# A change to a kernel

A Trainium2 kernel in raw Bass. Each change is traced through the code before it is run; then its result is given, and at the end why.

## The kernel

This version passes the check below. Parts that the changes do not touch are left out, as marked.

~~~python
from contextlib import ExitStack
import concourse.bass as bass
from concourse import mybir
ALU = mybir.AluOpType
ACT = mybir.ActivationFunctionType
AX = mybir.AxisListType
F32 = mybir.dt.float32
F16 = mybir.dt.float16
U32 = mybir.dt.uint32
P = 128
HEADS = 16
DH = 64
# ... lines 13 to 15 left out
PROB_BITS = 14
WF_BITS = 13
FLOOR = 1e-15
def flamingo_layer(nc, x, ctx_in, g_xattn, g_ffn, wq, wk, wv, wo, bo, ffn_w, ffn_b, logits, u, out):
    B, SQ, D = x.shape
    _, J, CD = ctx_in.shape
    ID = HEADS * DH
    HJ = HEADS * J
    NOPS = ffn_w.shape[0]
    KT = D // P
    CT = CD // P
    HP = ID // P
    BJ = B * J
    NQ = SQ // P
    NC = -(-HJ // P)
    PW = 2 * J
    BODY = (NC - 1) * P
    TAIL = HJ - BODY
    TH = TAIL // 2
    LOW = NC * P
    KEYS = 2 * NC * P
# ... lines 37 to 39 left out
    BANKS = [(h, min(h + HB, HEADS)) for h in range(0, HEADS, HB)]
# ... lines 41 to 44 left out
    with ExitStack() as stack:
        def sb(name, shape, dt=F32):
            return stack.enter_context(nc.sbuf_tensor(name, shape, dt))
        def sem(name):
            return stack.enter_context(nc.semaphore(name))
        class Carve:
            def __init__(self, base):
                self.base, self.at = base, 0
            def take(self, words):
                self.at += words
                return self.base[:, self.at - words:self.at]
        A_WORDS = B * HJ
        SLOT_WORDS = B * KEYS // 2
        assert HP * D <= A_WORDS
        fold_area = sb("fold_area", [P, (KT - 1) * SLOT_WORDS + A_WORDS])
        def folded(k):
            return fold_area[:, k * SLOT_WORDS:k * SLOT_WORDS + A_WORDS].bitcast(F16).rearrange("p (s b n) -> p s b n", s=2, b=B)
        a_split = [folded(k) for k in range(KT)]
# ... lines 63 to 75 stand in the diff
        slots = [slot(t) for t in range(KT)]
        vw_area = sb("vw_area", [P, KT * SLOT_WORDS])
        vw = vw_area[:, :].bitcast(F16).rearrange("p (t b c n) -> p t b c n", t=KT, b=B, n=P)
        c = Carve(vw_area)
        wv_raw = c.take(CT * ID).rearrange("p (k n) -> p k n", k=CT)
        ctx_raw = c.take(B * CD)[0:J, :].rearrange("p (b n) -> p b n", b=B)
        assert c.at <= SLOT_WORDS
        c.at = SLOT_WORDS
        wf_raw = c.take(KT * D).rearrange("p (k n) -> p k n", k=KT)
        c.at = 2 * SLOT_WORDS
        wk_raw = c.take(CT * ID).rearrange("p (k n) -> p k n", k=CT)
        ctxT = c.take(CT * BJ).rearrange("p (k n) -> p k n", k=CT)
        v_stage = [c.take(2 * BJ).rearrange("p (e n) -> p e n", e=2)]
        assert c.at <= 3 * SLOT_WORDS
        c.at = 3 * SLOT_WORDS
        wq_raw = c.take(KT * ID).rearrange("p (k n) -> p k n", k=KT)
        v_stage.append(c.take(2 * BJ).rearrange("p (e n) -> p e n", e=2))
        assert c.at <= 4 * SLOT_WORDS
        early = sb("early", [P, 8 * D])
        c = Carve(early)
        xs = c.take(D).bitcast(F16).rearrange("p (s n) -> p s n", s=2)
# ... lines 97 to 107 stand in the diff
        kT = c.take(HP * BJ).rearrange("p (h n) -> p h n", h=HP)
        wqT = c.take(HP * D).rearrange("p (h n) -> p h n", h=HP)
        c = Carve(late)
        x2s = c.take(D).bitcast(F16).rearrange("p (s n) -> p s n", s=2)
        probs = c.take(HJ)
        ps = c.take(KEYS // 2).bitcast(F16)
        pT = c.take(KEYS // 2).bitcast(F16).rearrange("p (c n) -> p c n", n=P)
# ... lines 115 to 123 left out
        VV, WO, KK, WQ, WF = range(5)
        FROM = [0, 6, 9, 14, 17]
        PARTS = [5, 2, 4, 2, 1]
        amax, top, pow2, rcp = red[:, 20:25], red[:, 25:30], red[:, 30:35], red[:, 35:40]
        scale_v, scale_q, scale_f, back_o = red[:, 40:41], red[:, 41:42], red[:, 42:43], red[:, 43:44]
# ... lines 129 to 136 left out
        bn1, mv1, rstd1, ve1 = stats[:, 0:6], stats[:, 6:8], stats[:, 8:9], stats[:, 9:10]
        bn2, mv2, rstd2, ve2 = stats[:, 12:18], stats[:, 18:20], stats[:, 20:21], stats[:, 21:22]
        mx, sums = stats[:, 24:40], stats[:, 40:56]
# ... lines 140 to 148 stand in the diff
        v_done, v_copied, v_scaled, v_scaled_end = sem("v_done"), sem("v_copied"), sem("v_scaled"), sem("v_scaled_end")
        k_done, k_copied = sem("k_done"), sem("k_copied")
# ... lines 151 to 157 stand in the diff
        v_staged, v_stage_hi, v_stage_lo = sem("v_staged"), sem("v_stage_hi"), sem("v_stage_lo")
        k_staged, k_stage_hi, k_stage_lo = sem("k_staged"), sem("k_stage_hi"), sem("k_stage_lo")
        vw_turned = [sem(f"vw_turned{t}") for t in range(KT)]
        pick_step, idx_ready, gate_ready = sem("pick_step"), sem("idx_ready"), sem("gate_ready")
        exp_scale_ready, o_scale_ready, f_scale_ready, bias_ready = (
            sem("exp_scale_ready"), sem("o_scale_ready"), sem("f_scale_ready"), sem("bias_ready"))
        x_loaded = [sem(f"x_loaded{r}") for r in range(B)]
        turn_due = sem("turn_due")
        out_stored = [sem(f"out_stored{r}") for r in range(2)]
        x_stats, x_var, ve1_ready, x_rstd, xn_ready, res_ready = (
            sem("x_stats"), sem("x_var"), sem("ve1_ready"), sem("x_rstd"), sem("xn_ready"), sem("res_ready"))
        x_hi, x_lo, xT_turned = sem("x_hi"), sem("x_lo"), sem("xT_turned")
        s_done, mx_ready, shifted, exp_done = sem("s_done"), sem("mx_ready"), sem("shifted"), sem("exp_done")
        sum_ready, rsum_ready, p_ready, p_hi, p_lo, pT_turned, pad_zeroed = (
            sem("sum_ready"), sem("rsum_ready"), sem("p_ready"), sem("p_hi"), sem("p_lo"), sem("pT_turned"), sem("pad_zeroed"))
        p_tail, pT_parts = sem("p_tail"), [sem(f"pT_part{i}") for i in range(3)]
        o_done, x2_ready, x2_stats, x2_var, ve2_ready, x2_rstd, x2n_ready, x2b_ready = (
            sem("o_done"), sem("x2_ready"), sem("x2_stats"), sem("x2_var"), sem("ve2_ready"), sem("x2_rstd"), sem("x2n_ready"), sem("x2b_ready"))
        x2_hi, x2_lo, x2T_turned, x2T_high, f_done, out_ready = (
            sem("x2_hi"), sem("x2_lo"), sem("x2T_turned"), sem("x2T_high"), sem("f_done"), sem("out_ready"))
# ... lines 178 to 190 left out
        def is_first(q, b):
            return isinstance(q, int) and (q, b) == (0, 0)
# ... lines 193 to 210 left out
        def steps(eng, step):
            for n in range(FIRST):
                step(*tile(0, 0, n))
            with eng.Fori(FIRST // B, FIRST // B + LOOPS) as q:
                for n in range(B):
                    step(*tile(q, FIRST % B, n))
            for n in range(FIRST + LOOPS * B, NT + 3):
                step(*tile(0, 0, n))
# ... lines 219 to 237 stand in the diff
            return pair_at(value_place(u))
        def key_bank(v):
            return pair_at(key_place(v))
        def query_bank(n):
            return pair_at(query_place(n))
# ... lines 243 to 261 stand in the diff
            return stage.rearrange("p e (b j) -> p e b j", b=B)
        def pair_of_heads(cols):
            return cols.rearrange("p b (e j) -> p e b j", e=2)
        def one_bank(first, e, start, stop):
            return banks[:, first + e, 0:BJ].rearrange("p (b j) -> p b j", b=B)[:, :, start:stop]
        LAST_LOWS = [(0, 0, BODY - (HP - 1) * PW, LOW), (0, BODY - (HP - 1) * PW, J, TAIL),
                     (1, 0, BODY + TH - (HJ - J), TAIL), (1, BODY + TH - (HJ - J), J, LOW + TAIL - TH)]
        def low(lo, value, scale, hi):
# ... lines 270 to 279 stand in the diff
            for n in range(2):
                cols = slice(n * ID // 2, (n + 1) * ID // 2)
                sp.dma_start(wk_raw[:, :, cols], wk.rearrange("(k p) n -> p k n", p=P)[:, :, cols]).then_inc(wk_loaded[n], 16)
            sp.wait_ge(idx_ready, 1)
            op = sp.value_load(pick_idx[0:1, 0:1], min_val=0, max_val=NOPS - 1)
            sp.dma_start(wf_raw, ffn_w[bass.ds(op, 1), :, :].rearrange("o (k p) n -> p (o k) n", p=P)).then_inc(wf_loaded, 16)
# ... lines 286 to 293 stand in the diff
            def turn_x(q1, b1):
                due(x_lo, nth(q1, b1) + 1)
                if positive(q1, b1, 2):
# ... lines 297 to 299 left out
            def load_x(ql, bl):
                sp.wait_ge(res_ready, nth(ql, bl) - 3)
                sp.dma_start(xin[:, bl, :], x[bl, bass.ds(ql * P, P), :]).then_inc(x_loaded[bl], 16)
            def turn_values(t, start=0, stop=B):
                sp.wait_ge(pads_set, KT)
                sp.wait_ge(vwT_tail, t + 1)
                sp.wait_ge(vwT_lo, lows_after((t + 1) * HP - 1))
                sp.wait_ge(v_stage_lo, staged_before((t + 1) * HP))
                if t == 0:
                    sp.wait_ge(v_done, HP)
                    sp.wait_ge(ctxT_done, B)
                if t == 1:
                    sp.wait_ge(parts_ready[WF], 1)
                if t >= 2:
                    sp.wait_ge(v_stage_lo, staged_before(UNITS))
                    sp.wait_ge(k_done, HP)
                if t == 3:
# ... lines 317 to 333 stand in the diff
                q3, b3 = tile(q, b, -3)
                ql, bl = tile(q, b, 3)
                def store():
                    store_at(q3, b3)
                def store_at(q3, b3):
                    sp.wait_ge(out_ready, nth(q3, b3) + 1)
                    sp.dma_start(out[b3, bass.ds(q3 * P, P), :], outb[:, b3 % 2, :]).then_inc(out_stored[b3 % 2], 16)
# ... lines 341 to 363 left out
                if valid(q):
# ... lines 365 to 370 left out
                    for piece in early:
                        for s, half_ready in enumerate((p_hi, p_lo)):
                            due(half_ready, pieces_done(q, b, piece))
                            sp.dma_start_transpose(turned[:, s * NC:s * NC + EARLY, :],
                                                   ps[:, s * LOW:s * LOW + EARLY * P]).then_inc(pT_parts[s], 16)
                    due(p_tail, nth(q, b) + 1)
                    if early:
                        sp.dma_start_transpose(turned[:, EARLY:NC, :], ps[:, EARLY * P:LOW]).then_inc(pT_parts[2], 16)
# ... lines 379 to 384 stand in the diff
            for r in range(2):
                sp.wait_ge(out_stored[r], 16 * (NT // 2))
        @block.gpsimd
        def _(pool):
# ... lines 389 to 392 left out
            pool.dma_start(gate_in[:, 0:1], g_xattn.rearrange("(a n) -> a n", a=1).to_broadcast([P, 1])).then_inc(gates_loaded, 16)
            pool.dma_start(gate_in[:, 1:2], g_ffn.rearrange("(a n) -> a n", a=1).to_broadcast([P, 1])).then_inc(gates_loaded, 16)
# ... lines 395 to 403 left out
            def residual(q1, b1):
                if positive(q1, b1, 4):
                    pool.wait_ge(out_ready, nth(q1, b1) - 3)
                nc.gpsimd.tensor_tensor(res[:, b1, :], xin[:, b1, :], bias[:, 0, :], ALU.add).then_inc(res_ready, 1)
# ... lines 408 to 414 stand in the diff
                nc.gpsimd.tensor_copy(hi, value).then_inc(v_stage_hi, 1)
# ... lines 416 to 424 stand in the diff
                pool.wait_ge(k_staged, n + 1)
                nc.gpsimd.tensor_copy(hi, value).then_inc(k_stage_hi, 1)
                pool.wait_ge(k_stage_hi, n + 1)
                nc.gpsimd.tensor_tensor(lo, value, hi, ALU.subtract).then_inc(k_stage_lo, 1)
            for n in range(staged_before(UNITS)):
                staged_value(n)
# ... lines 431 to 437 stand in the diff
            def weights_low():
                pool.wait_ge(wf_hi, 1)
                for k in range(KT):
                    nc.gpsimd.tensor_tensor(wf_split[:, 1, k, :], wf_again[:, k, :], wf_split[:, 0, k, :], ALU.subtract).then_inc(wf_lo, 1)
                pool.wait_ge(wf_lo, KT)
            def step(q, b):
# ... lines 444 to 462 left out
                if valid(q2):
                    pool.wait_ge(x2_lo if is_last(q2, b2) else x2n_ready, nth(q2, b2) + 1)
                    nc.gpsimd.tensor_tensor(res[:, b2, :], res[:, b2, :], bias[:, 1, :], ALU.add).then_inc(x2b_ready, 1)
# ... lines 466 to 472 stand in the diff
                               banks[:, b, 0:CT * J].rearrange("p (k n) -> p k n", k=CT)).then_inc(ctxT_copied, 1)
            act.wait_ge(small_loaded, 32)
            act.wait_ge(pick_step, 2)
# ... lines 476 to 480 left out
            nc.scalar.activation(pick[0:1, 48:56], pick[0:1, 40:48], ACT.Ln, scale=-1.0).then_inc(pick_step, 1)
            act.wait_ge(gates_loaded, 32)
            nc.scalar.activation(gates, gate_in, ACT.Tanh).then_inc(gate_ready, 1)
            def x_high(q1, b1):
                act.wait_ge(xn_ready, nth(q1, b1) + 1)
                if positive(q1, b1, 1):
                    act.wait_ge(xT_turned, nth(q1, b1, 16))
                nc.scalar.activation(xs[:, 0, :], xn, ACT.Copy, scale=2.0 ** XN_BITS).then_inc(x_hi, 1)
            for h0, h1 in V_GROUPS:
                act.wait_ge(v_done, h1)
                nc.scalar.copy(vT[:, h0:h1, :], banks[:, h0:h1, 0:BJ]).then_inc(v_copied, 1)
            def copy_k(h):
                act.wait_ge(k_done, h + 2)
# ... lines 494 to 500 stand in the diff
            copy_k(0)
            def value_high(t, h):
                u = t * HP + h
                act.wait_ge(vwT_done, 2 * (u + 1))
                if staged(u):
                    n = staged_before(u)
                    if n >= 2:
                        act.wait_ge(v_stage_lo, n - 1)
                    nc.scalar.copy(v_stage[n % 2], banks[:, value_bank(u):value_bank(u) + 2, 0:BJ]).then_inc(v_staged, 1)
                else:
                    nc.scalar.copy(pair_of_heads(slots[t][:, :, h * PW:(h + 1) * PW]), pair_banks(value_bank(u))).then_inc(vwT_hi, 1)
            for t in range(KT):
# ... lines 513 to 546 stand in the diff
            def step(q, b):
                q1, b1 = tile(q, b, 1)
                q2, b2 = tile(q, b, -2)
                if valid(q2):
# ... lines 551 to 553 left out
                    nc.scalar.activation(x2s[:, 0, :], x2n, ACT.Copy, scale=2.0 ** XN_BITS).then_inc(x2_hi, 1)
# ... lines 555 to 559 left out
                if valid(q):
# ... lines 561 to 565 left out
                    act.wait_ge(p_hi, pieces_done(q, b, last))
# ... lines 567 to 580 left out
            def exponentials(q, b, k):
                cols = slice(BANKS[k][0] * J, BANKS[k][1] * J)
                act.wait_ge(shifted, nth(q, b, NB) + k + 1)
                nc.scalar.activation(probs[:, cols], probs[:, cols], ACT.Exp, scale=exp_scale).then_inc(exp_done, 1)
            def probs_high(q, b, piece):
                h0, h1 = heads_of(piece)
# ... lines 587 to 594 left out
                nc.scalar.activation(ps[:, h0 * J:h1 * J], probs[:, h0 * J:h1 * J], ACT.Copy,
                                     scale=2.0 ** PROB_BITS).then_inc(p_hi, 1)
            steps(act, step)
        @block.vector
        def _(dve):
# ... lines 600 to 617 left out
            def power_of_two(m, bank, at=0):
                dve.wait_ge(amax_spread[m], 1)
                nc.vector.reduce_max(top[:, m:m + 1], banks[:, bank, at:at + P], AX.X).then_inc(pow_step[m], 1)
                dve.wait_ge(pow_step[m], 1)
                nc.vector.tensor_scalar(pow2[:, m:m + 1].bitcast(U32), top[:, m:m + 1].bitcast(U32), 0x7F800000, None,
                                        ALU.bitwise_and).then_inc(pow_step[m], 1)
                dve.wait_ge(pow_step[m], 2)
                nc.vector.reciprocal(rcp[:, m:m + 1], pow2[:, m:m + 1]).then_inc(pow_step[m], 1)
# ... lines 626 to 630 left out
            def x_normalized(q1, b1):
                dve.wait_ge(x_rstd, nth(q1, b1) + 1)
                nc.vector.tensor_scalar(xn, xin[:, b1, :], mv1[:, 0:1], rstd1, ALU.subtract, ALU.mult).then_inc(xn_ready, 1)
            def x_low(q1, b1):
                dve.wait_ge(x_hi, nth(q1, b1) + 1)
                low(xs[:, 1, :], xn, 2.0 ** XN_BITS, xs[:, 0, :]).then_inc(x_lo, 1)
# ... lines 637 to 657 left out
            nc.vector.scalar_tensor_tensor(out=scale_v, in0=rcp[:, VV:VV + 1], scalar=2.0 ** FOLD_BITS, in1=rcp[:, WO:WO + 1],
                                           op0=ALU.mult, op1=ALU.mult).then_inc(scale_v_ready, 1)
            dve.wait_ge(scale_v_ready, 1)
            for h0, h1 in ((0, 1), (1, 2), (2, 5)):
                nc.vector.tensor_scalar(vT[:, h0:h1, :], vT[:, h0:h1, :], scale_v, None, ALU.mult).then_inc(v_scaled, 1)
            def value_low(t, h):
# ... lines 664 to 667 left out
                dve.wait_ge(vwT_hi, highs_after(u))
                if h < HP - 1:
                    cols = slice(h * PW, (h + 1) * PW)
                    nc.vector.tensor_tensor(pair_of_heads(slots[t][:, :, LOW + h * PW:LOW + (h + 1) * PW]), pair_banks(first),
                                            pair_of_heads(slots[t][:, :, cols]), ALU.subtract).then_inc(vwT_lo, 1)
                else:
                    for e, start, stop, beyond in LAST_LOWS:
                        key = (HEADS - 2 + e) * J
                        nc.vector.tensor_tensor(slots[t][:, :, key + beyond + start:key + beyond + stop], one_bank(first, e, start, stop),
                                                slots[t][:, :, key + start:key + stop], ALU.subtract).then_inc(vwT_lo, 1)
            for t in range(KT):
# ... lines 679 to 739 stand in the diff
                                           in1=pow2[:, WQ:WQ + 1], op0=ALU.mult, op1=ALU.mult).then_inc(exp_scale_ready, 1)
            nc.vector.scalar_tensor_tensor(out=back_o, in0=pow2[:, VV:VV + 1], scalar=back * 2.0 ** -PROB_BITS,
                                           in1=pow2[:, WO:WO + 1], op0=ALU.mult, op1=ALU.mult).then_inc(o_scale_ready, 1)
            dve.wait_ge(gate_ready, 1)
            nc.vector.scalar_tensor_tensor(out=f_scale, in0=pow2[:, WF:WF + 1], scalar=2.0 ** (-WF_BITS - XN_BITS),
                                           in1=gates[:, 1:2], op0=ALU.mult, op1=ALU.mult).then_inc(f_scale_ready, 1)
            dve.wait_ge(o_scale_ready, 1)
            nc.vector.tensor_tensor(o_scale, back_o, gates[:, 0:1], ALU.mult).then_inc(o_scale_ready, 1)
# ... lines 748 to 750 left out
            def step(q, b):
# ... lines 752 to 755 left out
                def maxima(k):
                    h0, h1 = BANKS[k]
                    dve.wait_ge(s_done, nth(q, b, NB) + k + 1)
                    nc.vector.reduce_max(mx[:, h0:h1], by_head(s_ps[b % 2][:, k, 0:(h1 - h0) * J]), AX.X).then_inc(mx_ready, 1)
                def shift(k):
                    h0, h1 = BANKS[k]
# ... lines 762 to 764 left out
                def softmax(piece):
                    h0, h1 = heads_of(piece)
# ... lines 767 to 775 left out
                def probs_low(piece):
                    h0, h1 = heads_of(piece)
# ... lines 778 to 852 left out
        def _(pe):
            def split_products(ps, lhs, rhs, first, last):
                for n, (l, r) in enumerate(((0, 0), (0, 1), (1, 0))):
                    mm = nc.tensor.matmul(ps, lhs(l), rhs(r), start=first and n == 0, stop=last and n == 2)
                return mm
            def spread(m, bank, at=0):
                pe.wait_ge(amax_ready[m], 1)
                nc.tensor.transpose(banks[:, bank, at:at + P], amax[:, m:m + 1].to_broadcast([P, P]), ident[:, :]).then_inc(amax_spread[m], 1)
            def keep_running(count):
                for _ in range(count):
# ... lines 863 to 878 stand in the diff
                for k in range(CT):
                    mm = nc.tensor.matmul(banks[:, h, 0:BJ], wv_raw[:, k, h * P:(h + 1) * P], ctxT[:, k, :],
                                          start=k == 0, stop=k == CT - 1)
                mm.then_inc(v_done, 1)
            def keys_of(h):
                if h % (HP // 2) == 0:
                    pe.wait_ge(wk_loaded[h // (HP // 2)], 16)
                for k in range(CT):
                    mm = nc.tensor.matmul(banks[:, k_bank(h), 0:BJ], wk_raw[:, k, h * P:(h + 1) * P], ctxT[:, k, :],
                                          start=k == 0, stop=k == CT - 1)
                mm.then_inc(k_done, 1)
            pe.wait_ge(v_copied, 3)
            keys_of(0)
# ... lines 892 to 897 stand in the diff
                for h in (2 * n, 2 * n + 1):
                    for k in range(KT):
                        mm = nc.tensor.transpose(banks[:, query_bank(n) + h % 2, k * P:(k + 1) * P],
                                                 wq_raw[:, k, h * P:(h + 1) * P], ident[:, :])
                    mm.then_inc(wqT_done, 1)
            def value_bank_free(u):
                if staged(u):
                    pe.wait_ge(v_staged, staged_before(u) + 1)
                else:
                    pe.wait_ge(vwT_lo, lows_after(u))
# ... lines 908 to 936 stand in the diff
                    nc.tensor.matmul(banks[:, first + e, 0:BJ], weights[rows, h, t * P:(t + 1) * P], data[rows, h, :],
                                     start=True, stop=True).then_inc(done, 1)
            for t in range(KT):
                for h in range(HP):
                    u = t * HP + h
                    taken_before(value_place(u))
                    if u < 3:
                        pe.wait_ge(v_scaled, u + 1)
                    if u == 0:
                        pe.wait_ge(pow_step[WO], 1)
                    if u == 1:
                        pe.wait_ge(pow_step[VV], 1)
                    if u == 3:
                        pe.wait_ge(k_copied, 1)
# ... lines 951 to 988 stand in the diff
                    if positive(q, b, 2):
                        pe.wait_ge(shifted, nth(q, b, len(BANKS)) + n + 1 - 2 * len(BANKS))
                    elif is_first(q, b):
# ... lines 992 to 1076 left out
~~~

## The check

Each version is built for the chip and then run in the instruction-level simulator with its race detector on. The run must end, and the outputs must be finite and agree with the reference within bounds. A version can fail by a data race, a semaphore race, a deadlock, NaN or inf, wrong values, a read of memory that it has not written, or a refusal by the build. The simulator fills memory that was never written with NaN and refuses most reads of bytes that still belong to an earlier tile. The race detector takes semaphore waits and drains, with what follows from them, as order. Queue order serves between TensorE's matmuls and transposes, except in the row-tile case below; on another engine it does not order a compute instruction's write after an earlier compute instruction's read, whatever the distance. It also counts as data races, when nothing orders them, two engines on one PSUM bank and 32-partition quadrant, reads included; two matmuls from different row tiles of one tiling mode into one bank and quadrant; and two Pool instructions in which different Q7 cores both read or both write the same 16 partitions, the cores being counted from each operand's start partition. A wait on an engine's compute instruction covers its earlier compute instructions. Most reads of SBUF or PSUM bytes last written under another tensor's name are refused, padding included.

## Change 1, to the kernel above

~~~diff
--- before.py
+++ after.py
@@ -63,13 +63,14 @@
         wo_raw = fold_area[:, (KT - 1) * SLOT_WORDS:(KT - 1) * SLOT_WORDS + HP * D].rearrange("p (h n) -> p h n", h=HP)
         last_slot = sb("last_slot", [P, SLOT_WORDS])
         c = Carve(last_slot)
+        bias = c.take(2 * D).rearrange("p (k n) -> p k n", k=2)
         res = c.take(4 * D).rearrange("p (r n) -> p r n", r=4)
         outb = c.take(2 * D).rearrange("p (r n) -> p r n", r=2)
-        bias = c.take(2 * D).rearrange("p (k n) -> p k n", k=2)
         x2T = c.take(D).bitcast(F16).rearrange("p (s k n) -> p s k n", s=2, k=KT)
         x2n = c.take(D)
         assert c.at <= SLOT_WORDS
-        wf_again = last_slot[:, 2 * D:6 * D].rearrange("p (k n) -> p k n", k=KT)
+        assert 2 * D <= KEYS // 2
+        wf_again = last_slot[:, 4 * D:8 * D].rearrange("p (k n) -> p k n", k=KT)
         def slot(t):
             words = last_slot[:, :] if t == KT - 1 else fold_area[:, t * SLOT_WORDS:(t + 1) * SLOT_WORDS]
             return words.bitcast(F16).rearrange("p (b n) -> p b n", b=B)
@@ -97,11 +98,11 @@
         xin = c.take(4 * D).rearrange("p (r n) -> p r n", r=4)
         xT = c.take(2 * D).bitcast(F16).rearrange("p (r s k n) -> p r s k n", r=2, s=2, k=KT)
         xn = c.take(D)
+        c.at = 2 * D
+        vT = c.take(HP * BJ).rearrange("p (h n) -> p h n", h=HP)
+        assert c.at <= 7 * D
         c.at = 3 * D
-        vT = c.take(HP * BJ).rearrange("p (h n) -> p h n", h=HP)
-        assert c.at <= 8 * D
-        c.at = 3 * D
-        k_stage = c.take(2 * BJ).rearrange("p (e n) -> p e n", e=2)
+        k_stage = [c.take(2 * BJ).rearrange("p (e n) -> p e n", e=2), v_stage[1]]
         assert c.at <= 5 * D
         late = sb("late", [P, HP * D + HP * BJ])
         c = Carve(late)
@@ -140,9 +141,11 @@
         banks = stack.enter_context(nc.psum_tensor("banks", [P, 8, 512], F32))
         s_ps = [banks[:, 0:3, :], banks[:, 5:8, :]]
         o_ps, f_ps = banks[:, 3, :], banks[:, 4, :]
-        ctx_loaded, wf_loaded, small_loaded, gates_loaded, bias_loaded, wf_reloaded = (
-            sem("ctx_loaded"), sem("wf_loaded"), sem("small_loaded"), sem("gates_loaded"), sem("bias_loaded"), sem("wf_reloaded"))
-        wv_loaded, wo_loaded, wq_loaded, wk_loaded = ([sem(f"{w}_loaded{n}") for n in range(2)] for w in ("wv", "wo", "wq", "wk"))
+        wf_loaded, small_loaded, gates_loaded, bias_loaded, wf_reloaded = (
+            sem("wf_loaded"), sem("small_loaded"), sem("gates_loaded"), sem("bias_loaded"), sem("wf_reloaded"))
+        wo_loaded, wq_loaded, wk_loaded = ([sem(f"{w}_loaded{n}") for n in range(2)] for w in ("wo", "wq", "wk"))
+        ctx_loaded = [sem(f"ctx_loaded{b}") for b in range(B)]
+        wv_loaded = [sem(f"wv_loaded{n}") for n in range(3)]
         ident_zero, ident_ready, floor_set, consts_set, pads_set = (
             sem("ident_zero"), sem("ident_ready"), sem("floor_set"), sem("consts_set"), sem("pads_set"))
         ctxT_done, ctxT_copied = sem("ctxT_done"), sem("ctxT_copied")
@@ -151,7 +154,7 @@
         parts_ready, amax_ready, amax_spread, pow_step = (
             [sem(f"{w}{m}") for m in range(5)] for w in ("parts_ready", "amax_ready", "amax_spread", "pow_step"))
         scale_v_ready, scale_q_ready, scale_f_ready = sem("scale_v_ready"), sem("scale_q_ready"), sem("scale_f_ready")
-        wqT_done, wqT_copied, k_scaled = sem("wqT_done"), sem("wqT_copied"), [sem(f"k_scaled{n}") for n in range(2)]
+        wqT_done, wqT_copied = sem("wqT_done"), sem("wqT_copied")
         wf_scaled, wf_hi, wf_lo = sem("wf_scaled"), sem("wf_hi"), sem("wf_lo")
         a_done, a_hi, a_lo = sem("a_done"), sem("a_hi"), sem("a_lo")
         vwT_done, vwT_hi, vwT_tail, vwT_lo = sem("vwT_done"), sem("vwT_hi"), sem("vwT_tail"), sem("vwT_lo")
@@ -219,19 +222,24 @@
         UNITS = KT * HP
         ROUND = [0, 4, 6, 2]
         LOWS = 4
-        SPREAD_AT = 512 - P
-        STAGED_EACH = 5
-        VISITS = [7, 12, 17, 22]
+        STAGED_EACH = 4
+        PROJECTED_AFTER = [7, 10, 13]
+        SPREAD_AFTER = 18
+        TURNED_AFTER = 24
+        V_PIECES = [(0, 2), (2, 4), (4, 8)]
         V_GROUPS = [(0, 2), (2, 4), (4, 6), (6, 7), (7, 8)]
         K_ORDER = [KT - 1, *range(KT - 1)]
+        OTHERS = len(PROJECTED_AFTER) + 1 + HP // 2
         def value_place(u):
-            return u + 2 * sum(u > w for w in VISITS)
+            return u + sum(u > w for w in PROJECTED_AFTER) + 3 * (u > SPREAD_AFTER) + 2 * (u > TURNED_AFTER)
+        def project_place(n):
+            return value_place(PROJECTED_AFTER[n]) + 1
+        def spread_place():
+            return value_place(SPREAD_AFTER) + 1
         def query_place(n):
-            return value_place(VISITS[n]) + 1
-        def project_place(n):
-            return query_place(n) + 1
+            return spread_place() + 1 + n if n < 2 else value_place(TURNED_AFTER) + n - 1
         def key_place(v):
-            return UNITS + 2 * len(VISITS) + v
+            return UNITS + OTHERS + v
         def pair_at(place):
             return ROUND[place % len(ROUND)]
         def value_bank(u):
@@ -243,19 +251,13 @@
         def k_bank(h):
             return 2 + h if h < 2 else pair_at(project_place(h // 2 - 1)) + h % 2
         def staged(u):
-            return u % STAGED_EACH == 4
+            return u % STAGED_EACH == 1
         def staged_before(u):
-            return u // STAGED_EACH
+            return (u + 2) // STAGED_EACH
         def highs_after(u):
             return u + 1 - staged_before(u + 1)
         def lows_after(u):
             return highs_after(u) + (u + 1) // HP * (LOWS - 1)
-        def key_staged(v):
-            return v % STAGED_EACH == 3
-        def key_staged_before(v):
-            return (v + 1) // STAGED_EACH
-        def key_highs_after(v):
-            return v + 1 - key_staged_before(v + 1)
         def pair_banks(first):
             return banks[:, first:first + 2, 0:BJ].rearrange("p e (b j) -> p e b j", b=B)
         def pair_of_stage(stage):
@@ -270,10 +272,13 @@
             return nc.vector.scalar_tensor_tensor(out=lo, in0=value, scalar=scale, in1=hi, op0=ALU.mult, op1=ALU.subtract)
         @block.sync
         def _(sp):
-            sp.dma_start(ctx_raw, ctx_in.rearrange("b j d -> j b d")).then_inc(ctx_loaded, 16)
+            for b in range(B):
+                sp.dma_start(ctx_raw[:, b, :], ctx_in[b, :, :]).then_inc(ctx_loaded[b], 16)
+            for n, (h0, h1) in enumerate(V_PIECES):
+                cols = slice(h0 * P, h1 * P)
+                sp.dma_start(wv_raw[:, :, cols], wv.rearrange("(k p) n -> p k n", p=P)[:, :, cols]).then_inc(wv_loaded[n], 16)
             sp.dma_start(pick[0:1, 0:NOPS], logits.rearrange("(a n) -> a n", a=1)).then_inc(small_loaded, 16)
             sp.dma_start(pick[0:1, 8:8 + NOPS], u.rearrange("(a n) -> a n", a=1)).then_inc(small_loaded, 16)
-            sp.dma_start(wv_raw[:, :, ID // 2:ID], wv.rearrange("(k p) n -> p k n", p=P)[:, :, ID // 2:ID]).then_inc(wv_loaded[1], 16)
             for n in range(2):
                 rows = slice(n * HP // 2, (n + 1) * HP // 2)
                 sp.dma_start(wo_raw[:, rows, :], wo.rearrange("(h p) n -> p h n", p=P)[:, rows, :]).then_inc(wo_loaded[n], 16)
@@ -286,8 +291,7 @@
             for n in range(2):
                 rows = slice(n * KT // 2, (n + 1) * KT // 2)
                 sp.dma_start(wq_raw[:, rows, :], wq.rearrange("(k p) n -> p k n", p=P)[:, rows, :]).then_inc(wq_loaded[n], 16)
-            for r in range(2):
-                sp.dma_start(xin[:, r, :], x[r, 0:P, :]).then_inc(x_loaded[r], 16)
+            sp.dma_start(xin[:, 0, :], x[0, 0:P, :]).then_inc(x_loaded[0], 16)
             def due(semaphore, count):
                 sp.wait_ge(semaphore, count)
                 sp.sem_inc(turn_due, 1)
@@ -317,17 +321,22 @@
                     sp.wait_ge(wqT_done, HP)
                     sp.wait_ge(parts_ready[WQ], 2)
                 for b in range(start, stop):
+                    if t == KT - 1 and b == B - 1:
+                        sp.wait_ge(k_stage_lo, staged_before(UNITS))
                     sp.dma_start_transpose(vw[:, t, b, :, :], slots[t][:, b, :]).then_inc(vw_turned[t], 16)
             for t in range(KT - 1):
                 turn_values(t)
+            sp.wait_ge(vwT_done, 2 * UNITS)
             turn_x(0, 0)
             turn_values(KT - 1, 0, B // 2)
             turn_x(0, 1)
-            turn_values(KT - 1, B // 2, B)
-            sp.wait_ge(vw_turned[KT - 1], 16 * B)
+            sp.wait_ge(vw_turned[KT - 1], 16 * B // 2)
             sp.dma_start(bias[:, 0, :], bo.rearrange("(a n) -> a n", a=1).to_broadcast([P, D])).then_inc(bias_loaded, 16)
             sp.dma_start(bias[:, 1, :], ffn_b[bass.ds(op, 1), :].to_broadcast([P, D])).then_inc(bias_loaded, 16)
-            sp.dma_start(wf_again, ffn_w[bass.ds(op, 1), :, :].rearrange("o (k p) n -> p (o k) n", p=P)).then_inc(wf_reloaded, 16)
+            turn_values(KT - 1, B // 2, B)
+            def load_wf():
+                sp.wait_ge(vw_turned[KT - 1], 16 * B)
+                sp.dma_start(wf_again, ffn_w[bass.ds(op, 1), :, :].rearrange("o (k p) n -> p (o k) n", p=P)).then_inc(wf_reloaded, 16)
             def step(q, b):
                 q1, b1 = tile(q, b, 1)
                 q2, b2 = tile(q, b, -2)
@@ -379,6 +388,8 @@
                     due(p_lo, pieces_done(q, b, last))
                     start = NC + EARLY if early else 0
                     sp.dma_start_transpose(turned[:, start:, :], ps[:, start * P:]).then_inc(pT_turned, 16)
+                if is_first(q, b):
+                    load_wf()
                 if is_last(q, b):
                     store()
             steps(sp, step)
@@ -408,7 +419,7 @@
             for t in range(KT):
                 nc.gpsimd.memset(slots[t].rearrange("p b (s n) -> p (b s) n", s=2)[:, :, BODY + TAIL + TH:LOW], 0.0).then_inc(pads_set, 1)
             def staged_value(n):
-                t, h = divmod(n * STAGED_EACH + 4, HP)
+                t, h = divmod(n * STAGED_EACH + 1, HP)
                 value = pair_of_stage(v_stage[n % 2])
                 hi, lo = (pair_of_heads(slots[t][:, :, at + h * PW:at + (h + 1) * PW]) for at in (0, LOW))
                 pool.wait_ge(v_staged, n + 1)
@@ -416,9 +427,9 @@
                 pool.wait_ge(v_stage_hi, n + 1)
                 nc.gpsimd.tensor_tensor(lo, value, hi, ALU.subtract).then_inc(v_stage_lo, 1)
             def staged_key(n):
-                turn, h = divmod(n * STAGED_EACH + 3, HP)
+                turn, h = divmod(n * STAGED_EACH + 1, HP)
                 k = K_ORDER[turn]
-                value = pair_of_stage(k_stage)
+                value = pair_of_stage(k_stage[n % 2])
                 hi, lo = (pair_of_heads(a_split[k][:, s, :, h * PW:(h + 1) * PW]) for s in range(2))
                 if k < KT - 1:
                     pool.wait_ge(vw_turned[k], 16 * B)
@@ -431,7 +442,7 @@
                 if n == 4:
                     x_scale(0, 0)
             x_scale(0, 1)
-            for n in range(key_staged_before(UNITS)):
+            for n in range(staged_before(UNITS)):
                 staged_key(n)
             pool.wait_ge(a_done, 2 * UNITS)
             nc.gpsimd.memset(ps.rearrange("p (s n) -> p s n", s=2)[:, :, BODY + TAIL + TH:LOW], 0.0).then_inc(pad_zeroed, 1)
@@ -466,7 +477,6 @@
             steps(pool, step)
         @block.scalar
         def _(act):
-            act.dma_start(wv_raw[:, :, 0:ID // 2], wv.rearrange("(k p) n -> p k n", p=P)[:, :, 0:ID // 2]).then_inc(wv_loaded[0], 16)
             for b in range(B):
                 act.wait_ge(ctxT_done, b + 1)
                 nc.scalar.copy(ctxT[:, :, b * J:(b + 1) * J],
@@ -494,7 +504,9 @@
                 nc.scalar.copy(kT[:, h:h + 2, :], banks[:, k_bank(h):k_bank(h) + 2, 0:BJ]).then_inc(k_copied, 1)
             def copy_q(n):
                 act.wait_ge(wqT_done, 2 * n + 2)
-                nc.scalar.copy(wqT[:, 2 * n:2 * n + 2, :], banks[:, query_bank(n):query_bank(n) + 2, :]).then_inc(wqT_copied, 1)
+                act.wait_ge(scale_q_ready, 1)
+                nc.scalar.activation(wqT[:, 2 * n:2 * n + 2, :], banks[:, query_bank(n):query_bank(n) + 2, :], ACT.Copy,
+                                     scale=scale_q).then_inc(wqT_copied, 1)
             act.wait_ge(scale_v_ready, 1)
             act.wait_ge(v_copied, len(V_GROUPS))
             nc.scalar.activation(vT[:, 5:HP, :], vT[:, 5:HP, :], ACT.Copy, scale=scale_v).then_inc(v_scaled_end, 1)
@@ -513,34 +525,36 @@
                 for h in range(HP):
                     value_high(t, h)
                     u = t * HP + h
-                    if u in VISITS:
-                        n = VISITS.index(u)
-                        copy_q(n)
-                        if n < len(VISITS) - 1:
-                            copy_k(2 * n + 2)
-                    if u == VISITS[3] + 3:
-                        act.wait_ge(scale_q_ready, 1)
-                        nc.scalar.activation(kT[:, 0:HP // 2, :], kT[:, 0:HP // 2, :], ACT.Copy, scale=scale_q).then_inc(k_scaled[0], 1)
-                act.wait_ge(vwT_hi, highs_after((t + 1) * HP - 1))
-                nc.scalar.copy(slots[t][:, :, LOW + BODY:LOW + BODY + TAIL], slots[t][:, :, BODY:HJ]).then_inc(vwT_tail, 1)
+                    if h == HP - 1:
+                        act.wait_ge(vwT_hi, highs_after(u))
+                        nc.scalar.copy(slots[t][:, :, LOW + BODY:LOW + BODY + TAIL], slots[t][:, :, BODY:HJ]).then_inc(vwT_tail, 1)
+                    if u in PROJECTED_AFTER:
+                        copy_k(2 * PROJECTED_AFTER.index(u) + 2)
+                    if u in (SPREAD_AFTER + 1, SPREAD_AFTER + 2):
+                        copy_q(u - SPREAD_AFTER - 1)
+                    if u == TURNED_AFTER:
+                        x_high(0, 0)
+                        copy_q(2)
+                        copy_q(3)
+            act.dma_start(xin[:, 1, :], x[1, 0:P, :]).then_inc(x_loaded[1], 16)
             for turn, k in enumerate(K_ORDER):
                 if k < KT - 1:
                     act.wait_ge(vw_turned[k], 16 * B)
                 for h in range(HP):
                     v = turn * HP + h
                     act.wait_ge(a_done, 2 * (v + 1))
-                    if key_staged(v):
-                        n = key_staged_before(v)
-                        if n:
-                            act.wait_ge(k_stage_lo, n)
-                        nc.scalar.copy(k_stage, banks[:, key_bank(v):key_bank(v) + 2, 0:BJ]).then_inc(k_staged, 1)
+                    if staged(v):
+                        n = staged_before(v)
+                        if n == 0:
+                            act.wait_ge(v_stage_lo, staged_before(UNITS))
+                        if n >= 2:
+                            act.wait_ge(k_stage_lo, n - 1)
+                        nc.scalar.copy(k_stage[n % 2], banks[:, key_bank(v):key_bank(v) + 2, 0:BJ]).then_inc(k_staged, 1)
                     else:
                         nc.scalar.copy(pair_of_heads(a_split[k][:, 0, :, h * PW:(h + 1) * PW]), pair_banks(key_bank(v))).then_inc(a_hi, 1)
-                    if v == 1:
-                        x_high(0, 0)
-                    if v == 20:
+                    if v == 22:
                         x_high(0, 1)
-            act.wait_ge(k_stage_lo, key_staged_before(UNITS))
+            act.wait_ge(k_stage_lo, staged_before(UNITS))
             for r in range(2, B):
                 act.dma_start(xin[:, r, :], x[r, 0:P, :]).then_inc(x_loaded[r], 16)
             act.wait_ge(exp_scale_ready, 1)
@@ -679,61 +693,56 @@
                 for h in range(HP):
                     value_low(t, h)
                     u = t * HP + h
-                    if u == VISITS[0]:
+                    if u == PROJECTED_AFTER[0]:
                         dve.wait_ge(wf_loaded, 16)
                         part(WF, 0, wf_raw)
                         largest(WF)
                         key_part(0)
-                    if u in VISITS[1:3]:
-                        n = VISITS.index(u)
+                    if u in PROJECTED_AFTER[1:]:
+                        n = PROJECTED_AFTER.index(u)
                         dve.wait_ge(wq_loaded[n - 1], 16)
                         part(WQ, n - 1, wq_raw[:, (n - 1) * KT // 2:n * KT // 2, :])
                         key_part(n)
-                    if u == VISITS[1] + 1:
-                        dve.wait_ge(k_copied, 3)
-                        power_of_two(WF, k_bank(4), SPREAD_AT)
-                        dve.wait_ge(pow_step[WF], 3)
-                        nc.vector.tensor_scalar(scale_f, rcp[:, WF:WF + 1], 2.0 ** WF_BITS, None, ALU.mult).then_inc(scale_f_ready, 1)
-                    if u == VISITS[2]:
+                    if u == PROJECTED_AFTER[2] + 1:
                         largest(WQ)
-                    if u == VISITS[2] + 2:
                         key_part(3)
                         largest(KK)
-                    if u == VISITS[3]:
+                    if u == PROJECTED_AFTER[2] + 3:
                         x_moments(0, 0)
                         dve.wait_ge(x_stats, 1)
                         x_variance()
-                    if u == VISITS[3] + 1:
-                        power_of_two(KK, pair_at(project_place(3)))
-                        power_of_two(WQ, pair_at(project_place(3)) + 1)
+                    if u == SPREAD_AFTER:
+                        power_of_two(KK, pair_at(spread_place()))
+                        power_of_two(WQ, pair_at(spread_place()) + 1)
                         dve.wait_ge(pow_step[KK], 3)
                         dve.wait_ge(pow_step[WQ], 3)
                         nc.vector.scalar_tensor_tensor(out=scale_q, in0=rcp[:, KK:KK + 1], scalar=2.0 ** FOLD_BITS, in1=rcp[:, WQ:WQ + 1],
                                                        op0=ALU.mult, op1=ALU.mult).then_inc(scale_q_ready, 1)
-                        dve.wait_ge(scale_q_ready, 1)
-                    if u == VISITS[3] + 4:
-                        nc.vector.tensor_scalar(kT[:, HP // 2:HP, :], kT[:, HP // 2:HP, :], scale_q, None, ALU.mult).then_inc(k_scaled[1], 1)
+                        power_of_two(WF, pair_at(spread_place()), P)
+                    if u == TURNED_AFTER - 1:
+                        x_normalized(0, 0)
+                    if u == TURNED_AFTER + 1:
+                        x_low(0, 0)
+            dve.wait_ge(pow_step[WF], 3)
+            nc.vector.tensor_scalar(scale_f, rcp[:, WF:WF + 1], 2.0 ** WF_BITS, None, ALU.mult).then_inc(scale_f_ready, 1)
             for turn, k in enumerate(K_ORDER):
                 if k < KT - 1:
                     dve.wait_ge(vw_turned[k], 16 * B)
                 for h in range(HP):
                     v = turn * HP + h
                     cols = slice(h * PW, (h + 1) * PW)
-                    if not key_staged(v):
-                        dve.wait_ge(a_hi, key_highs_after(v))
+                    if not staged(v):
+                        dve.wait_ge(a_hi, highs_after(v))
                         nc.vector.tensor_tensor(pair_of_heads(a_split[k][:, 1, :, cols]), pair_banks(key_bank(v)),
                                                 pair_of_heads(a_split[k][:, 0, :, cols]), ALU.subtract).then_inc(a_lo, 1)
-                    if v == 0:
-                        x_normalized(0, 0)
-                    if v == 2:
-                        x_low(0, 0)
+                    if v == 5:
                         x_moments(0, 1)
-                    if v == 3:
+                    if v == 6:
                         dve.wait_ge(x_stats, 2)
                         x_variance()
-                    if v == 6:
+                    if v == 10:
                         x_normalized(0, 1)
-                    if v == 22:
+                    if v == 24:
                         x_low(0, 1)
             back = 2.0 ** -FOLD_BITS
             nc.vector.scalar_tensor_tensor(out=exp_scale, in0=pow2[:, KK:KK + 1], scalar=back * 2.0 ** -XN_BITS * DH ** -0.5,
@@ -863,16 +872,17 @@
                     nc.tensor.transpose(banks[:, HP - 1, 0:P], ident[:, :], ident[:, :])
             pe.wait_ge(ident_ready, 1)
             keep_running(14)
-            pe.wait_ge(ctx_loaded, 16)
             for b in range(B):
+                pe.wait_ge(ctx_loaded[b], 16)
                 for k in range(CT):
                     mm = nc.tensor.transpose(banks[:, b, k * J:(k + 1) * J], ctx_raw[:, b, k * P:(k + 1) * P], ident[0:J, 0:J])
                 mm.then_inc(ctxT_done, 1)
-            keep_running(8)
+            keep_running(4)
             pe.wait_ge(ctxT_copied, B)
             for h in range(HP):
-                if h % (HP // 2) == 0:
-                    pe.wait_ge(wv_loaded[h // (HP // 2)], 16)
+                for n, (h0, h1) in enumerate(V_PIECES):
+                    if h == h0:
+                        pe.wait_ge(wv_loaded[n], 16)
                 if h == HP - 1:
                     pe.wait_ge(v_copied, 1)
                     spread(WO, 0)
@@ -892,6 +902,7 @@
             spread(VV, 4)
             keys_of(1)
             def query_turned(n):
+                taken_before(query_place(n))
                 if n == 0:
                     for half in range(2):
                         pe.wait_ge(wq_loaded[half], 16)
@@ -908,29 +919,27 @@
             def query_bank_free(n):
                 pe.wait_ge(wqT_copied, n + 1)
             def project_bank_free(n):
-                if n < len(VISITS) - 1:
-                    pe.wait_ge(k_copied, n + 2)
-                    if n == 1:
-                        pe.wait_ge(pow_step[WF], 1)
+                pe.wait_ge(k_copied, n + 2)
+            def spread_bank_free():
+                for m in (KK, WQ, WF):
+                    pe.wait_ge(pow_step[m], 1)
+            def key_bank_free(v):
+                if staged(v):
+                    pe.wait_ge(k_staged, staged_before(v) + 1)
                 else:
-                    pe.wait_ge(pow_step[KK], 1)
-                    pe.wait_ge(pow_step[WQ], 1)
-            def key_bank_free(v):
-                if key_staged(v):
-                    pe.wait_ge(k_staged, key_staged_before(v) + 1)
-                else:
-                    pe.wait_ge(a_lo, key_highs_after(v))
+                    pe.wait_ge(a_lo, highs_after(v))
             def taken_before(place):
                 last = place - len(ROUND)
-                for n in range(len(VISITS)):
-                    if last == query_place(n):
-                        return query_bank_free(n)
-                    if last == project_place(n):
-                        return project_bank_free(n)
+                if last in map(query_place, range(HP // 2)):
+                    return query_bank_free([query_place(n) for n in range(HP // 2)].index(last))
+                if last in map(project_place, range(len(PROJECTED_AFTER))):
+                    return project_bank_free([project_place(n) for n in range(len(PROJECTED_AFTER))].index(last))
+                if last == spread_place():
+                    return spread_bank_free()
                 if last >= key_place(0):
                     key_bank_free(last - key_place(0))
                 elif last >= 0:
-                    value_bank_free(last - 2 * sum(last > project_place(n) for n in range(len(VISITS))))
+                    value_bank_free([value_place(u) for u in range(UNITS)].index(last))
             def unit(first, weights, data, t, h, done):
                 for e in range(2):
                     rows = slice(DH * e, DH * e + DH)
@@ -951,38 +960,38 @@
                     if u == 5:
                         pe.wait_ge(v_scaled_end, 1)
                     unit(value_bank(u), wo_raw, vT, t, h, vwT_done)
-                    if u in VISITS:
-                        n = VISITS.index(u)
-                        taken_before(query_place(n))
-                        query_turned(n)
+                    if u in PROJECTED_AFTER:
+                        n = PROJECTED_AFTER.index(u)
                         taken_before(project_place(n))
-                        if n < len(VISITS) - 1:
-                            if n == 1:
-                                spread(WF, k_bank(2 * n + 2), SPREAD_AT)
-                            keys_of(2 * n + 2)
-                            keys_of(2 * n + 3)
-                        else:
-                            spread(KK, pair_at(project_place(n)))
-                            spread(WQ, pair_at(project_place(n)) + 1)
+                        keys_of(2 * n + 2)
+                        keys_of(2 * n + 3)
+                    if u == SPREAD_AFTER:
+                        taken_before(spread_place())
+                        spread(KK, pair_at(spread_place()))
+                        spread(WQ, pair_at(spread_place()) + 1)
+                        spread(WF, pair_at(spread_place()), P)
+                        query_turned(0)
+                        query_turned(1)
+                    if u == TURNED_AFTER:
+                        query_turned(2)
+                        query_turned(3)
             pe.wait_ge(k_copied, HP // 2)
             pe.wait_ge(wqT_copied, HP // 2)
             for turn, k in enumerate(K_ORDER):
                 for h in range(HP):
                     v = turn * HP + h
-                    if v in (0, HP // 2):
-                        pe.wait_ge(k_scaled[v // (HP // 2)], 1)
                     taken_before(key_place(v))
                     unit(key_bank(v), wqT, kT, k, h, a_done)
             LAST_TURN = UNITS - HP
             def keys_folded(n):
                 taken = max(v for v in range(UNITS) if key_bank(v) == n // 2 * 2)
                 needed = LAST_TURN + -(-BANKS[n][1] // 2) - 1
-                pe.wait_ge(a_lo, key_highs_after(max(taken, needed)))
-                pe.wait_ge(k_stage_lo, key_staged_before(needed + 1))
-                pe.wait_ge(k_staged, key_staged_before(max(taken, needed) + 1))
+                pe.wait_ge(a_lo, highs_after(max(taken, needed)))
+                pe.wait_ge(k_stage_lo, staged_before(needed + 1))
+                pe.wait_ge(k_staged, staged_before(max(taken, needed) + 1))
             def all_folded():
-                pe.wait_ge(a_lo, key_highs_after(UNITS - 1))
-                pe.wait_ge(k_stage_lo, key_staged_before(UNITS))
+                pe.wait_ge(a_lo, highs_after(UNITS - 1))
+                pe.wait_ge(k_stage_lo, staged_before(UNITS))
             def scores(q, b):
                 pe.wait_ge(xT_turned, nth(q, b, 16) + 16)
                 for n, (h0, h1) in enumerate(BANKS):
~~~

### Trace

1. Hunks in order.
 - `last_slot`: `bias` moves to the front, `res` and `outb` shift, and `wf_again` moves to words 4D:8D.
 - `early`: `vT` moves to 2D. `k_stage` becomes two buffers, the second being `v_stage[1]`.
 - Semaphores: `ctx_loaded` is one per batch, `wv_loaded` has three, `k_scaled` is gone.
 - Schedule: `VISITS` is replaced by `PROJECTED_AFTER`, `SPREAD_AFTER` and `TURNED_AFTER`, and one staging rule (`u % 4 == 1`) serves values and keys.
 - SP: split context and wv loads, xin[0] only, a guard on the last transpose, early bias loads, `load_wf` in the first step.
 - Pool: new unit numbers and a two-deep `k_stage`.
 - ACT: `copy_q` scales by `scale_q`, x_high(0,0) moves earlier, and xin[1] is loaded here.
 - DVE: parts, spreads and x work move. WF's power of two joins KK's and WQ's.
 - PE: new waits, places and the spread block.

2. Sizes. `banks` and the transposes give D = 512, KT = 4, B = 4, HP = 8, UNITS = 32. J is not printed. Three score banks and the `vT` assert allow about 77, which would give BJ = 308, LOW = 1280, KEYS = 2560, SLOT_WORDS = 5120. `last_slot` then carves 10D = 5120, exactly the slot. `vT` ends at 1024 + 2464 = 3488, under 7D = 3584. These fit.

3. Does `bias` overwrite slot 3 before its transpose? It covers words 0:1024, inside batch 0 (0:1280). SP waits `vw_turned[KT - 1], 16 * B // 2` = 32, and only batches 0 and 1 have been issued by then, so 32 means both are complete. res[0] and res[1] occupy 1024:2048, also below 2560. `wf_again` reaches batches 2 and 3, and `load_wf` waits for 64. Its consumers' call sites are left out, so an early `wf_reloaded` wait cannot be ruled out or asserted.

4. The `early` overlaps. xin[0] is D:2D and clear of `vT`. xin[1] is 2D:3D, inside `vT`; ACT issues that load after value_high(3, 7), whose wait is `vwT_done` ≥ 64, so PE has finished reading `vT`. xT (5D:7D) also overlaps, and `sp.wait_ge(vwT_done, 2 * UNITS)` precedes turn_x(0, 0). xn at 7D:8D is free for x_normalized at u = 23.

5. k_stage[1] is `v_stage[1]`, at words 4096:4712 of vw region 3, within batch 3 (3840:5120). The last transpose waits `k_stage_lo` ≥ staged_before(32) = 34 // 4 = 8, and there are eight staged keys. ACT waits `v_stage_lo` ≥ 8 at n = 0 before reusing it. From n = 2, `k_stage_lo` ≥ n − 1 frees the buffer used two turns before. Keys with k = 3 come first and need no `vw_turned[3]`, so there is no cycle.

6. Does x_scale(0, 1) on Pool block the keys? It needs the variance from DVE at v = 6. ACT stages v = 1 into buffer 0 and v = 5 into buffer 1, with no `k_stage_lo` wait until v = 9. PE at v = 6 needs only key 2's low. DVE therefore reaches v = 6, and Pool proceeds. WAR on mv1 and xn: `x_low(0, 0)` waits `x_hi`, which follows `xn_ready`; x_normalized(0, 1) waits `x_rstd` 2, which follows a DVE increment later than x_low. Both are ordered.

7. Places. Values 0–7 sit at 0–7, projections at 8, 12, 16; values 14–18 at 17–21, spread at 22, queries at 23 and 24, values 19–24 at 25–30, queries at 31 and 32, values 25–31 at 33–39, keys from 40. No duplicates. First: place 8 frees u = 4, with lows_after(4) = 5 − 1 = 4, matching units 0, 2, 3, 4. Middle: place 22 frees u = 15; place 26 (u = 20) frees the spread with pow_step of KK, WQ and WF. Last value: place 39 frees place 35, u = 27. lows_after(7) = 6 + 3 = 9, which equals five plus four. Counts hold.

8. Spread banks. pair_at(22) = ROUND[2] = 6. PE runs `spread(KK, pair_at(spread_place()))` into bank 6 columns 0:128, `spread(WQ, pair_at(spread_place()) + 1)` into bank 7, then `spread(WF, pair_at(spread_place()), P)` into bank 6 columns 128:256. KK and WF share bank 6, on all four quadrants.

9. When does DVE read bank 6? At u = 18 it calls `power_of_two(KK, pair_at(spread_place()))`, which waits `amax_spread[m]` for KK only and then does `reduce_max(top..., banks[:, bank, at:at + P])`. KK's increment is attached to PE's first transpose, and it covers that transpose and earlier ones, not the WF transpose two instructions later.

10. Does anything hold the WF transpose back? `spread` waits `amax_ready[WF]`, produced by `largest(WF)` at u = 7, so it is long satisfied. No wait on `pow_step[KK]` precedes it; `spread_bank_free` comes only at place 26. In the other direction, value_low(18)'s printed wait is `vwT_hi`, and power_of_two is printed in full up to its reduction; no printed wait names `amax_spread[WF]` before the KK read. The read and the write are unordered.

11. Do disjoint columns excuse it? The Trainium skill's PSUM page says a TensorE write and a VectorE read in the same bank and quadrant collide even on different columns, and the check counts it as well. The removed code had `dve.wait_ge(k_copied, 3)` before reading WF beside the projected keys in one bank, and kept KK and WQ in separate banks; that wait went with its block. WF's own read is later than all three transposes and, by `amax_spread[WF]`, is ordered after its write.

12. Remaining places. `copy_q` waits `scale_q_ready`, which DVE raises at u = 18, before ACT's u = 19; its PSUM input and SBUF output are legal for ScalarE. key_part(3) at u = 14 follows copy_k(6), issued at u = 13. The three wv pieces match heads 0, 2 and 4.

13. Weighing. The address moves and staging counts close. The first fault to be met is the unordered pair in bank 6: PE's WF transpose against DVE's KK maximum, with no semaphore path either way. It lies ahead of any question about `load_wf`. The forecast is a reported data race of the PSUM bank kind.

Verdict before the run: it fails with a data race (chance of passing: 8 in 100).

### Result

The version failed with a data race.

~~~text
PsumBankConflict: PSUM bank conflict (core 0): DVE READ(banks) and the earlier PE WRITE(banks) both use PSUM bank 6, partitions 0-31, and nothing orders them: the earlier instruction is PE instruction #121 and engine DVE is only synchronized with PE instructions through #119.
Prior Instruction I-2627 :  PE Matmult wait:S[amax_ready4]>=1 out=[dt.float32@banks_set+3200:[[4096, 128], [1, 128]]] in=[dt.float32@ident_set:[[128, 128], [1, 128]], dt.float32@red_set+24:[[64, 128], [0, 128]]] start_tensor_calc=True stop_tensor_calc=True is_transpose=True tile_size=(128, 128) tile_position=(0, 0)  update:S[amax_spread4]++1
Current Instruction I-1571 : DVE TensorReduce wait:S[amax_spread2]>=1 out=[dt.float32@red_set+27:[[64, 128], [1, 1]]] in=[dt.float32@banks_set+3072:[[4096, 128], [1, 128]]] op=AluOpType.max axis=AxisListType.X  update:S[pow_step2]++1
~~~

## Trying a fix

Steps 8 to 10 found it: PE #121 is the WF transpose (`amax_spread4`) into bank 6, and DVE's KK maximum (`amax_spread2`) is synchronized only through #119. DVE must wait for #121; waiting there leaves PE's order alone. Bank 7 holds only WQ, so needs nothing.

~~~diff
--- before.py
+++ after.py
@@ -713,4 +713,5 @@
                         x_variance()
                     if u == SPREAD_AFTER:
+                        dve.wait_ge(amax_spread[WF], 1)
                         power_of_two(KK, pair_at(spread_place()))
                         power_of_two(WQ, pair_at(spread_place()) + 1)
~~~

The wait covers the WF transpose and PE's earlier KK and WQ ones, so all three maxima follow every write to banks 6 and 7. No cycle arises: after KK, PE needs only `amax_ready` of WQ and WF, raised by u = 14 and u = 7, and its next writer of bank 6 waits for all three `pow_step` counts. The remaining risk is a hidden second fault, chiefly the later `load_wf`, whose consumers are left out. Chance of passing: 86 in 100.

The patched version passed the check.

It was not run on a chip. The wait cures the fault and keeps the change whole. It also orders DVE's KK maximum after the WQ transpose into bank 7, an order that the fault did not call for. Another place would be PE: a wait for `pow_step[KK]` before `spread(WF, ...)`, holding PE instead; that was not run. The doubt about `load_wf` rested on left-out lines, and no second fault showed.

## Why change 1 failed

The rule is in the Trainium skill's PSUM page: two engines that access one bank and quadrant at the same time collide, even at disjoint columns, so their accesses have to be ordered. Before the change, `dve.wait_ge(k_copied, 3)` covered the WF maximum, since that copy follows the key matmuls beside it in the bank.

A chip would be exposed too: the page reports an error status and wrong data for readers when such accesses overlap. Whether they overlap in time here was not run.

The trace in hindsight. Steps 8 to 11 decided it, and they hold. The places, the bank and the staging counts recount.

Step 2's J of about 77 is an estimate, since its value is not printed. The ends of `vT` in step 2 and of `v_stage[1]` in step 5 lean on it; the slot of 5120 words follows from the asserts on `vT` and `last_slot` alone. Step 3 left the `wf_reloaded` consumers open because they are left out. The patched version keeps `load_wf` as it is and passes, which settles that doubt for the check, not for a chip.

To carry over. When two engines access one PSUM bank and quadrant, check that semaphores order each access of the one before or after each access of the other, whichever columns they touch. A wait on one of several transposes packed into the bank does not cover the later ones.
